# A change to a kernel

A Trainium2 kernel in raw Bass for eight cores. Each change is traced through the code before it is run; then its result is given, and at the end why.

## The inputs

From the reference program:

~~~python
kernel_name = 'mk_seq_postln_d1_jaxref_1024_d87385'
def setup_inputs(seed: int = 0):
    np.random.seed(seed)
    _w = jnp.asarray
    def _L0_attn_setup():
        import jax, jax.numpy as jnp
        import numpy as np
        SEQ_LEN = 2048
        DIM_EMB = 1024
        DIM_K = 1024
        DIM_V = 1024
        BATCH = 4
        key = jax.random.key(seed)
        kx, kq, kk, kv, ko = jax.random.split(key, 5)
        s = DIM_EMB ** (-0.5)
        return {'x': jax.random.normal(kx, (BATCH, SEQ_LEN, DIM_EMB), dtype=jnp.float32), 'Wq': jax.random.normal(kq, (DIM_EMB, DIM_K), dtype=jnp.float32) * s, 'Wk': jax.random.normal(kk, (DIM_EMB, DIM_K), dtype=jnp.float32) * s, 'Wv': jax.random.normal(kv, (DIM_EMB, DIM_V), dtype=jnp.float32) * s, 'Wo': jax.random.normal(ko, (DIM_V, DIM_V), dtype=jnp.float32) * DIM_V ** (-0.5)}
    _L0_attn_in = _L0_attn_setup()
    def _L0_ffn_setup():
        import jax, jax.numpy as jnp
        import numpy as np
        DIM = 1024
        HIDDEN = 3072
        SCALE = 1.0 / 127.0
        def _dequant(w_int, dtype):
            return w_int.astype(dtype) * jnp.asarray(SCALE, dtype)
        key = jax.random.key(seed)
        k_x, k_g, k_u, k_d = jax.random.split(key, 4)
        x = jax.random.normal(k_x, (4, 2048, DIM), dtype=jnp.float32)
        w_gate = jax.random.randint(k_g, (HIDDEN, DIM), -127, 128, dtype=jnp.int32)
        w_up = jax.random.randint(k_u, (HIDDEN, DIM), -127, 128, dtype=jnp.int32)
        w_down = jax.random.randint(k_d, (DIM, HIDDEN), -127, 128, dtype=jnp.int32)
        return {'x': x, 'w_gate': w_gate, 'w_up': w_up, 'w_down': w_down}
    _L0_ffn_in = _L0_ffn_setup()
    _d = {
        "L0_attn_x": _L0_attn_in["x"],
        "L0_attn_Wq": _L0_attn_in["Wq"],
        "L0_attn_Wk": _L0_attn_in["Wk"],
        "L0_attn_Wv": _L0_attn_in["Wv"],
        "L0_attn_Wo": _L0_attn_in["Wo"],
        "L0_ffn_w_gate": _L0_ffn_in["w_gate"],
        "L0_ffn_w_up": _L0_ffn_in["w_up"],
        "L0_ffn_w_down": _L0_ffn_in["w_down"],
    }
    _x0 = _d["L0_attn_x"]
    _d["L0_attn_x"] = jax.random.normal(jax.random.fold_in(jax.random.key(seed), 1), (16, 2048, 1024), dtype=_x0.dtype)
    del _x0
    return _d
~~~

## The kernel

This version passes the check below. Lines that stand in the diff are not repeated here, as marked.

~~~python
# ... lines 1 to 17 stand in the diff
H = 3072
NT = S // P
ND = D // P
NH = H // P
# ... lines 22 to 209 stand in the diff
    xt_d = nc.dram_tensor("xt", [SEQ_PER_CORE, NG, P, ND, 512], F32, kind="ExternalInput")
    wqt_d = nc.dram_tensor("wqt", [ND, P, D], F32, kind="ExternalInput")
    wkt_d = nc.dram_tensor("wkt", [ND, P, D], F32, kind="ExternalInput")
    wvt_d = nc.dram_tensor("wvt", [ND, P, D], F32, kind="ExternalInput")
    wo_d = nc.dram_tensor("wo", [ND, P, D], F32, kind="ExternalInput")
    wgu_d = nc.dram_tensor("wgu", [NH, P, 2, ND, P], I32, kind="ExternalInput")
    wdt_d = nc.dram_tensor("wdt", [NH // 4, P, 4, D], I32, kind="ExternalInput")
    out_d = nc.dram_tensor("out", [SEQ_PER_CORE, S, D], F32, kind="ExternalOutput")
# ... lines 218 to 496 stand in the diff
    nb = x.shape[0]
    xt = np.ascontiguousarray(x.reshape(nb, NG, 512, ND, P).transpose(0, 1, 4, 3, 2))
    wqt = np.ascontiguousarray(np.asarray(L0_attn_Wq, dtype=np.float32).T).reshape(ND, P, D)
    wkt = np.ascontiguousarray(np.asarray(L0_attn_Wk, dtype=np.float32).T).reshape(ND, P, D)
    wvt = np.ascontiguousarray(np.asarray(L0_attn_Wv, dtype=np.float32).T).reshape(ND, P, D)
    wo = np.ascontiguousarray(np.asarray(L0_attn_Wo, dtype=np.float32)).reshape(ND, P, D)
    wg = np.asarray(L0_ffn_w_gate, dtype=np.int32).reshape(NH, P, ND, P).transpose(0, 3, 2, 1)
    wu = np.asarray(L0_ffn_w_up, dtype=np.int32).reshape(NH, P, ND, P).transpose(0, 3, 2, 1)
# ... lines 505 to 511 stand in the diff
        in_maps.append({"x": x[q], "xt": xt[q], "wqt": wqt, "wkt": wkt, "wvt": wvt, "wo": wo,
                        "wgu": wgu, "wdt": wdt})
# ... lines 514 to 519 stand in the diff
~~~

## The check

Each version is built for the chip and then run in the instruction-level simulator with its race detector on. The run must end, and the outputs must be finite and agree with the reference within bounds. A version can fail by a data race, a semaphore race, a deadlock, NaN or inf, wrong values, a read of memory that it has not written, or a refusal by the build. The simulator fills memory that was never written with NaN and refuses most reads of bytes that still belong to an earlier tile. The race detector takes semaphore waits and drains, with what follows from them, as order. Queue order serves between TensorE's matmuls and transposes, except in the row-tile case below; on another engine it does not order a compute instruction's write after an earlier compute instruction's read, whatever the distance. It also counts as data races, when nothing orders them, two engines on one PSUM bank and 32-partition quadrant, reads included; two matmuls from different row tiles of one tiling mode into one bank and quadrant; and two Pool instructions in which different Q7 cores both read or both write the same 16 partitions, the cores being counted from each operand's start partition. A wait on an engine's compute instruction covers its earlier compute instructions. Most reads of SBUF or PSUM bytes last written under another tensor's name are refused, padding included.

## Change 1, to the kernel above

~~~diff
--- before.py
+++ after.py
@@ -1,17 +1,13 @@
-import bisect
 import numpy as np
-import ml_dtypes
 import concourse.bass as bass
 import concourse.mybir as mybir
 from concourse.bass_utils import run_bass_kernel_spmd
 F32 = mybir.dt.float32
 BF16 = mybir.dt.bfloat16
 I32 = mybir.dt.int32
-U8 = mybir.dt.uint8
 AF = mybir.ActivationFunctionType
 ALU = mybir.AluOpType
 AX = mybir.AxisListType
-NPBF = ml_dtypes.bfloat16
 P = 128
 S = 2048
 D = 1024
@@ -22,188 +18,22 @@
 NG = NT // 4
 SEQ_PER_CORE = 2
 N_CORES = 8
+NU = SEQ_PER_CORE * NT
+NB = SEQ_PER_CORE * NG
 INV_SQRT_DK = 1.0 / 32.0
 DEQ = 1.0 / 127.0
 EPS = 1e-5
-BLOCK_METHOD = {"pe": "tensor", "act": "scalar", "dve": "vector", "pool": "gpsimd", "sp": "sync"}
-class _Op:
-    __slots__ = ("i", "eng", "fn", "deps", "name", "flag", "dma_key", "sem_id", "val", "know")
-    def __init__(self, i, eng, fn, deps, name, dma_key):
-        self.i, self.eng, self.fn, self.deps, self.name, self.dma_key = i, eng, fn, deps, name, dma_key
-        self.flag = False
-        self.sem_id = None
-        self.val = None
-        self.know = None
-class Builder:
-    def __init__(self, nc):
-        self.nc = nc
-        self.ops = []
-        self.lw = {}
-        self.rd = {}
-        self.name_keys = {}
-        self.alias_deps = {}
-        self.coarse_keys = set()
-    @staticmethod
-    def _key_name(k):
-        return k[0] if isinstance(k, tuple) else k
-    def op(self, eng, fn, reads=(), writes=(), name="", dma_key=None):
-        i = len(self.ops)
-        deps = set()
-        for r in reads:
-            if r in self.lw:
-                deps.add(self.lw[r])
-        for w in writes:
-            if w in self.lw:
-                deps.add(self.lw[w])
-            for r_ in self.rd.get(w, ()):
-                deps.add(r_)
-            ad = self.alias_deps.get(self._key_name(w))
-            if ad:
-                deps |= ad
-        deps.discard(i)
-        o = _Op(i, eng, fn, deps, name, dma_key)
-        self.ops.append(o)
-        for r in reads:
-            self.rd.setdefault(r, []).append(i)
-            self.name_keys.setdefault(self._key_name(r), set()).add(r)
-        for w in writes:
-            self.lw[w] = i
-            self.rd[w] = []
-            self.name_keys.setdefault(self._key_name(w), set()).add(w)
-        return i
-    def dma(self, queue, fn, reads=(), writes=(), key=None, name="", coarse=False):
-        if key is None:
-            key = "dq_" + queue
-        if coarse:
-            self.coarse_keys.add(key)
-        return self.op(queue, fn, reads, writes, name, dma_key=key)
-    def pending_ops_of(self, tensor_name):
-        out = set()
-        for k in self.name_keys.get(tensor_name, ()):
-            if k in self.lw:
-                out.add(self.lw[k])
-            out.update(self.rd.get(k, ()))
-        return out
-    def add_alias_deps(self, tensor_name, dep_ops):
-        if dep_ops:
-            self.alias_deps.setdefault(tensor_name, set()).update(dep_ops)
-    def finalize_and_emit(self, final_wait_keys=()):
-        nc = self.nc
-        ops = self.ops
-        for o in ops:
-            last = {}
-            kept = set()
-            for d in o.deps:
-                p = ops[d]
-                if p.dma_key is not None:
-                    kept.add(d)
-                elif not (p.eng == o.eng and p.eng in ("pe", "sp")):
-                    last[p.eng] = max(d, last.get(p.eng, -1))
-            o.deps = kept | set(last.values())
-            for d in last.values():
-                ops[d].flag = True
-        eng_sems = {}
-        dma_sems = {}
-        for o in ops:
-            if o.dma_key is not None:
-                if o.dma_key not in dma_sems:
-                    dma_sems[o.dma_key] = nc.alloc_semaphore(name=("sd_" + str(o.dma_key))[:30])
-            elif o.flag and o.eng not in eng_sems:
-                eng_sems[o.eng] = nc.alloc_semaphore(name="se_" + o.eng)
-        eng_counts = {}
-        dma_counts = {}
-        for o in ops:
-            if o.dma_key is not None:
-                c = dma_counts.get(o.dma_key, 0) + 16
-                dma_counts[o.dma_key] = c
-                o.sem_id = ("d", o.dma_key)
-                o.val = c
-            elif o.flag:
-                c = eng_counts.get(o.eng, 0) + 1
-                eng_counts[o.eng] = c
-                o.sem_id = ("e", o.eng)
-                o.val = c
-        key_idx = {}
-        for o in ops:
-            if o.dma_key in self.coarse_keys:
-                key_idx.setdefault(o.dma_key, []).append(o.i)
-        def eff_val(p, oi):
-            if p.dma_key in self.coarse_keys:
-                return 16 * bisect.bisect_left(key_idx[p.dma_key], oi)
-            return p.val
-        last_on_eng = {}
-        for o in ops:
-            know = dict(last_on_eng.get(o.eng, {}))
-            for d in sorted(o.deps):
-                p = ops[d]
-                if p.sem_id is None:
-                    continue
-                v = eff_val(p, o.i)
-                if know.get(p.sem_id, 0) < v:
-                    know[p.sem_id] = v
-                for k, v2 in p.know.items():
-                    if know.get(k, 0) < v2:
-                        know[k] = v2
-            o.know = know
-            last_on_eng[o.eng] = know
-        ops_by_eng = {}
-        for o in ops:
-            ops_by_eng.setdefault(o.eng, []).append(o)
-        n_waits = [0]
-        def emit_for(eng_key):
-            def body(eng):
-                know = {}
-                for o in ops_by_eng[eng_key]:
-                    for d in sorted(o.deps):
-                        p = ops[d]
-                        if p.sem_id is None:
-                            continue
-                        v = eff_val(p, o.i)
-                        if know.get(p.sem_id, 0) >= v:
-                            continue
-                        sem = dma_sems[p.sem_id[1]] if p.sem_id[0] == "d" else eng_sems[p.sem_id[1]]
-                        eng.wait_ge(sem, v)
-                        n_waits[0] += 1
-                        know[p.sem_id] = v
-                        for k, v2 in p.know.items():
-                            if know.get(k, 0) < v2:
-                                know[k] = v2
-                    ins = o.fn(eng)
-                    if o.sem_id is not None:
-                        ins.then_inc(dma_sems[o.sem_id[1]] if o.sem_id[0] == "d" else eng_sems[o.sem_id[1]],
-                                     16 if o.sem_id[0] == "d" else 1)
-                    for k, v2 in o.know.items():
-                        if know.get(k, 0) < v2:
-                            know[k] = v2
-                if eng_key == "sp":
-                    for k in final_wait_keys:
-                        if k in dma_counts and know.get(("d", k), 0) < dma_counts[k]:
-                            eng.wait_ge(dma_sems[k], dma_counts[k])
-            return body
-        with nc.Block() as block:
-            keys = set(ops_by_eng) | ({"sp"} if final_wait_keys else set())
-            for eng_key in keys:
-                ops_by_eng.setdefault(eng_key, [])
-                getattr(block, BLOCK_METHOD[eng_key])(emit_for(eng_key))
-        return {"n_ops": len(ops), "n_waits": n_waits[0],
-                "n_by_eng": {k: len(v) for k, v in ops_by_eng.items()}}
-class Layout:
-    def __init__(self, nc, b):
-        self.nc = nc
-        self.b = b
-        avail = nc.sbuf_bytes_remaining - 1024
-        backing = nc.alloc_sbuf_tensor("backing", [P, avail], U8)
-        self.base = nc.lookup_mloc(backing).addr
-        self.size = avail
-        self.spans = []
-    def place(self, name, off, shape, dtype):
-        nbytes = int(np.prod(shape[1:])) * mybir.dt.size(dtype)
-        assert off % 32 == 0 and off + nbytes <= self.size, (name, off, nbytes, self.size)
-        for other, o2, n2 in self.spans:
-            if off < o2 + n2 and o2 < off + nbytes:
-                self.b.add_alias_deps(name, self.b.pending_ops_of(other))
-        self.spans.append((name, off, nbytes))
-        return self.nc.alloc_sbuf_tensor_at(name, list(shape), dtype, offset=self.base + off)
+KB = 1024
+NXR = 3
+NXT = 6
+NV = 17
+NW0 = 10
+def q_index(G, m):
+    return m if G == 0 else step_index(4 * (G - 1) + m // 2) + m % 2
+def step_index(u):
+    return 8 + 4 * min(u, NU - 4) + 2 * max(u - (NU - 4), 0)
+def v_index(u, h):
+    return step_index(u) + (2 if u < NU - 4 else 0) + h
 def build_program():
     nc = bass.Bass("TRN2", target_bir_lowering=False)
     x_d = nc.dram_tensor("x", [SEQ_PER_CORE, S, D], F32, kind="ExternalInput")
@@ -218,279 +48,410 @@
     y_dram = nc.dram_tensor("ydram", [SEQ_PER_CORE * S, D], F32, kind="Internal")
     ybf_dram = nc.dram_tensor("ybf", [SEQ_PER_CORE * S, D], BF16, kind="Internal")
     PS = nc.alloc_psum_tensor("PS", [P, 4096], F32)
-    def bank(k, width=512, n=1):
-        return PS[:, k * 512:k * 512 + (width if n == 1 else n * 512)], [f"K{k + i}" for i in range(n)]
-    b = Builder(nc)
-    lay = Layout(nc, b)
-    KB = 1024
-    identb = lay.place("identb", 0, [P, P], BF16)
-    maskb = lay.place("maskb", 256, [P, P], BF16)
-    nmax = lay.place("nmax", 512, [P, 2], F32)
-    rs = lay.place("rs", 544, [P, 4], F32)
-    ri = lay.place("ri", 576, [P, 4], F32)
-    mhalf = lay.place("mhalf", 608, [P, 1], F32)
-    stats = lay.place("stats", 640, [P, 2, 2, 6], F32)
-    mv = lay.place("mv", 736, [P, 2, 2], F32)
-    ve = lay.place("ve", 768, [P, 2], F32)
-    rstd = lay.place("rstd", 800, [P, 2], F32)
-    NXR = 3
-    xr = [lay.place(f"xr{i}", 2 * KB + 4 * KB * i, [P, D], F32) for i in range(NXR)]
-    sg = [lay.place(f"sg{i}", 14 * KB + 2 * KB * i, [P, 512], F32) for i in range(2)]
-    NW0 = 10
-    W = {}
-    def place_w(hc, off):
-        W[hc] = lay.place(f"w{hc}", off, [P, 2, ND, P], BF16)
-    for hc in range(NW0):
-        place_w(hc, 18 * KB + 4 * KB * hc)
+    avail = nc.sbuf_bytes_remaining - 1024
+    backing = nc.alloc_sbuf_tensor("backing", [P, avail], mybir.dt.uint8)
+    base = nc.lookup_mloc(backing).addr
+    def at(name, off, shape, dtype):
+        return nc.alloc_sbuf_tensor_at(name, list(shape), dtype, offset=base + off)
+    def bank(k, width=512):
+        return PS[:, k * 512:k * 512 + width]
+    identb = at("identb", 0, [P, P], BF16)
+    maskb = at("maskb", 256, [P, P], BF16)
+    nmax = at("nmax", 512, [P, 2], F32)
+    rs = at("rs", 544, [P, 4], F32)
+    ri = at("ri", 576, [P, 4], F32)
+    mhalf = at("mhalf", 608, [P, 1], F32)
+    stats = at("stats", 640, [P, 2, 2, 6], F32)
+    mv = at("mv", 736, [P, 2, 2], F32)
+    ve = at("ve", 768, [P, 2], F32)
+    rstd = at("rstd", 800, [P, 2], F32)
+    xr = [at(f"xr{i}", 2 * KB + 4 * KB * i, [P, D], F32) for i in range(NXR)]
+    sg = [at(f"sg{i}", 14 * KB + 2 * KB * i, [P, 512], F32) for i in range(2)]
     R = 58 * KB
-    A = lay.place("A", R, [P, ND, D], BF16)
-    B = lay.place("B", R + 16 * KB, [P, ND, D], BF16)
-    wq = [lay.place(f"wq{i}", R + 32 * KB + 2 * KB * i, [P, D], BF16) for i in range(ND)]
-    wk = [lay.place(f"wk{i}", R + 130 * KB + 2 * KB * i, [P, D], BF16) for i in range(ND)]
-    wv = [lay.place(f"wv{i}", R + 96 * KB + 2 * KB * i, [P, D], BF16) for i in range(ND)]
-    wo = [lay.place(f"wo{i}", R + 112 * KB + 2 * KB * i, [P, D], BF16) for i in range(ND)]
-    NXT = 6
-    xT = [lay.place(f"xT{i}", R + 48 * KB + 8 * KB * i, [P, ND, 512], BF16) for i in range(NXT)]
-    def cast_load(name, dst, src):
-        b.dma("pool", lambda e: e.dma_start(out=dst, in_=src), writes=[(name,)], key=name)
-    def load_xt(G):
-        sl = G % NXT
-        cast_load(f"xT{sl}", xT[sl][:], xt_d.ap()[G // NG, G % NG])
-    def load_w(hc):
-        cast_load(f"w{hc}", W[hc][:], wgu_d.ap()[hc])
-    for i in range(ND):
-        cast_load(f"wq{i}", wq[i][:], wqt_d.ap()[i])
-        cast_load(f"wk{i}", wk[i][:], wkt_d.ap()[i])
-    for i in range(ND):
-        cast_load(f"wv{i}", wv[i][:], wvt_d.ap()[i])
-        cast_load(f"wo{i}", wo[i][:], wo_d.ap()[i])
-    for G in range(NG):
-        load_xt(G)
-    b.op("pool", lambda e: e.memset(mhalf[:], -0.5), writes=[("mhalf",)])
-    b.op("pool", lambda e: e.memset(identb[:], 0.0), writes=[("identb",)])
-    b.op("pool", lambda e: e.affine_select(out=identb[:], in_=identb[:], compare_op=ALU.not_equal,
-                                           fill=1.0, base=0, pattern=[[-1, P]], channel_multiplier=1),
-         reads=[("identb",)], writes=[("identb",)])
-    b.op("pool", lambda e: e.memset(maskb[:], 0.0), writes=[("maskb",)])
-    b.op("pool", lambda e: e.affine_select(out=maskb[:], in_=maskb[:], compare_op=ALU.is_ge,
-                                           fill=-1e30, base=0, pattern=[[-1, P]], channel_multiplier=1),
-         reads=[("maskb",)], writes=[("maskb",)])
-    load_xt(4)
-    load_xt(5)
-    for hc in range(NW0):
-        load_w(hc)
-    def mm(out, lhsT, rhs, start, stop, reads, keys):
-        b.op("pe", lambda e: e.matmul(out, lhsT, rhs, start=start, stop=stop), reads=reads, writes=keys)
-    def weight_product(lw, lname, rw, rname, dst, dname, scale):
-        for half in range(2):
-            for kc in range(ND):
+    A = at("A", R, [P, ND, D], BF16)
+    B = at("B", R + 16 * KB, [P, ND, D], BF16)
+    wq = [at(f"wq{i}", R + 32 * KB + 2 * KB * i, [P, D], BF16) for i in range(ND)]
+    wk = [at(f"wk{i}", R + 130 * KB + 2 * KB * i, [P, D], BF16) for i in range(ND)]
+    wv = [at(f"wv{i}", R + 96 * KB + 2 * KB * i, [P, D], BF16) for i in range(ND)]
+    wo = [at(f"wo{i}", R + 112 * KB + 2 * KB * i, [P, D], BF16) for i in range(ND)]
+    xT = [at(f"xT{i}", R + 48 * KB + 8 * KB * i, [P, ND, 512], BF16) for i in range(NXT)]
+    qT = [at(f"qT{i}", R + 32 * KB + 8 * KB * i, [P, ND, 512], BF16) for i in range(2)]
+    V = [at(f"v{i}", R + 96 * KB + 2 * KB * i, [P, D], BF16) for i in range(NV)]
+    E = [at(f"E{i}", R + 130 * KB + 4 * KB * i, [P, S], BF16) for i in range(2)]
+    ET = [at(f"ET{i}", R + 138 * KB + 4 * KB * i, [P, NT, P], BF16) for i in range(2)]
+    w_off = ([18 * KB + 4 * KB * i for i in range(NW0)] + [R + 4 * KB * i for i in range(4)]
+             + [R + 64 * KB + 4 * KB * i for i in range(4)] + [R + 96 * KB + 4 * KB * i for i in range(6)])
+    W = [at(f"w{i}", w_off[i], [P, 2, ND, P], BF16) for i in range(NH)]
+    wd_off = [48, 56, 80, 88, 130, 138]
+    wd = [at(f"wd{j}", R + wd_off[j] * KB, [P, 4, D], BF16) for j in range(6)]
+    yT = [at(f"yT{i}", R + o * KB, [P, ND, 512], BF16) for i, o in enumerate((32, 120))]
+    hT = [at(f"h{i}", R + (16 * KB + KB * i if i < 16 else 40 * KB + KB * (i - 16)), [P, 512], BF16)
+          for i in range(NH)]
+    def sem(name):
+        return nc.alloc_semaphore(name=name)
+    wq_in = [sem(f"wq_in{i}") for i in range(ND)]
+    wk_in = [sem(f"wk_in{i}") for i in range(ND)]
+    wv_in = [sem(f"wv_in{i}") for i in range(ND)]
+    wo_in = [sem(f"wo_in{i}") for i in range(ND)]
+    xt_in = [sem(f"xt_in{i}") for i in range(NXT)]
+    w_in = [sem(f"w_in{i}") for i in range(NH)]
+    wd_in = [sem(f"wd_in{i}") for i in range(6)]
+    xr_in = [sem(f"xr_in{i}") for i in range(NXR)]
+    yt_in = [sem(f"yt_in{i}") for i in range(2)]
+    et_in = [sem(f"et_in{i}") for i in range(2)]
+    y_out = [sem(f"y_out{i}") for i in range(NXR)]
+    yb_out = [sem(f"yb_out{i}") for i in range(NXR)]
+    o_out = [sem(f"o_out{i}") for i in range(NXR)]
+    pe_wp = sem("pe_wp")
+    pe_proj = sem("pe_proj")
+    pe_sc = sem("pe_sc")
+    pe_att = sem("pe_att")
+    pe_gu = sem("pe_gu")
+    pe_dn = sem("pe_dn")
+    act_wp = sem("act_wp")
+    act_proj = sem("act_proj")
+    act_exp = sem("act_exp")
+    act_silu = sem("act_silu")
+    dve_wp = sem("dve_wp")
+    dve_nmax = sem("dve_nmax")
+    dve_ri = sem("dve_ri")
+    dve_res = sem("dve_res")
+    dve_st = sem("dve_st")
+    dve_mv = sem("dve_mv")
+    dve_nrm = sem("dve_nrm")
+    dve_h = sem("dve_h")
+    pool_const = sem("pool_const")
+    pool_ve = sem("pool_ve")
+    pool_rstd = sem("pool_rstd")
+    def y_stores(u):
+        return 16 * (u // NXR + 1)
+    def out_stores(v):
+        return 16 * (v // NXR + 1)
+    def pe_program(e):
+        for p in range(2):
+            lw, rw = (wq, wk) if p == 0 else (wv, wo)
+            l_in, r_in = (wq_in, wk_in) if p == 0 else (wv_in, wo_in)
+            for half in range(2):
+                for kc in range(ND):
+                    if half == 0:
+                        e.wait_ge(l_in[kc], 16)
+                        e.wait_ge(r_in[kc], 16)
+                    for i in range(4):
+                        for h in range(2):
+                            if kc == 0 and p + half > 0:
+                                e.wait_ge(dve_wp if h else act_wp, (2 * p + half - 1) * 4 + i + 1)
+                            c = (half * 4 + i) * P
+                            mm = e.matmul(bank(2 * i + h), lw[kc][:, c:c + P], rw[kc][:, h * 512:(h + 1) * 512],
+                                          start=kc == 0, stop=kc == ND - 1)
+                            if kc == ND - 1:
+                                mm.then_inc(pe_wp, 1)
+        def project_q(G, m):
+            n = q_index(G, m)
+            if m == 0:
+                e.wait_ge(xt_in[G % NXT], 16 * (G // NXT + 1))
+            if n == 0:
+                e.wait_ge(act_wp, 16)
+                e.wait_ge(dve_wp, 16)
+            if n >= 2:
+                e.wait_ge(act_proj, n - 1)
+            for dc in range(ND):
+                mm = e.matmul(bank(4 + (n + 1) % 2), A[:, dc, m * P:(m + 1) * P], xT[G % NXT][:, dc, :],
+                              start=dc == 0, stop=dc == ND - 1)
+            mm.then_inc(pe_proj, 1)
+        def project_v(u):
+            c = (u % 4) * P
+            for h in range(2):
+                n = v_index(u, h)
+                e.wait_ge(act_proj, n - 1)
+                for dc in range(ND):
+                    mm = e.matmul(bank(4 + (n + 1) % 2), xT[(u // 4) % NXT][:, dc, c:c + P],
+                                  B[:, dc, h * 512:(h + 1) * 512], start=dc == 0, stop=dc == ND - 1)
+                mm.then_inc(pe_proj, 1)
+        def scores(u):
+            s, t = divmod(u, NT)
+            g, j = divmod(t, 4)
+            q = qT[(u // 4) % 2]
+            e.wait_ge(act_proj, q_index(u // 4, ND - 1) + 1)
+            if u == 0:
+                e.wait_ge(pool_const, 2)
+            else:
+                e.wait_ge(act_exp, u)
+            for c in range(g + 1):
+                w = 512 if c < g else (j + 1) * P
+                for dc in range(ND):
+                    mm = e.matmul(bank(c, w), q[:, dc, j * P:(j + 1) * P], xT[(4 * s + c) % NXT][:, dc, 0:w],
+                                  start=dc == 0, stop=dc == ND - 1)
+                    if c == g and dc == 0:
+                        e.matmul(PS[:, c * 512 + j * P:c * 512 + (j + 1) * P], identb[:], maskb[:],
+                                 start=False, stop=False)
+            mm.then_inc(pe_sc, 1)
+        def attend(u):
+            s, t = divmod(u, NT)
+            e.wait_ge(et_in[u % 2], 16 * (u // 2 + 1))
+            e.wait_ge(act_proj, v_index(u, 1) + 1)
+            if u > 0:
+                e.wait_ge(dve_res, u)
+            for h in range(2):
+                for k in range(t + 1):
+                    mm = e.matmul(bank(6 + h), ET[u % 2][:, k, :], V[(s * NT + k) % NV][:, h * 512:(h + 1) * 512],
+                                  start=k == 0, stop=k == t)
+            mm.then_inc(pe_att, 1)
+        for m in range(ND):
+            project_q(0, m)
+        for u in range(NU):
+            if u // 4 + 1 < NB:
+                project_q(u // 4 + 1, 2 * (u % 4))
+                project_q(u // 4 + 1, 2 * (u % 4) + 1)
+            project_v(u)
+            scores(u)
+            if u > 0:
+                attend(u - 1)
+        attend(NU - 1)
+        for n in range(NB):
+            e.wait_ge(yt_in[n % 2], 16 * (n // 2 + 1))
+            for hc in range(NH):
+                g = n * NH + hc
+                if n == 0:
+                    e.wait_ge(w_in[hc], 16)
+                for k in range(2):
+                    if g < 2:
+                        e.wait_ge(act_exp, NU)
+                    else:
+                        e.wait_ge(dve_h if k else act_silu, g - 1)
+                    for dc in range(ND):
+                        mm = e.matmul(bank(2 * (hc % 2) + k), W[hc][:, k, dc, :], yT[n % 2][:, dc, :],
+                                      start=dc == 0, stop=dc == ND - 1)
+                    mm.then_inc(pe_gu, 1)
+            for i in range(4):
+                v = 4 * n + i
+                p0 = 4 + 2 * (v % 2)
+                e.wait_ge(dve_h, (n + 1) * NH)
+                if v < 2:
+                    e.wait_ge(dve_res, NU)
+                    e.wait_ge(act_proj, v_index(NU - 1, 1) + 1)
+                else:
+                    e.wait_ge(dve_res, NU + v - 1)
+                for hc in range(NH):
+                    if v == 0 and hc % 4 == 0:
+                        e.wait_ge(wd_in[hc // 4], 16)
+                    for h in range(2):
+                        mm = e.matmul(bank(p0 + h), hT[hc][:, i * P:(i + 1) * P],
+                                      wd[hc // 4][:, hc % 4, h * 512:(h + 1) * 512],
+                                      start=hc == 0, stop=hc == NH - 1)
+                mm.then_inc(pe_dn, 1)
+    def act_program(e):
+        for p in range(2):
+            dst = A if p == 0 else B
+            for half in range(2):
                 for i in range(4):
-                    for h in range(2):
-                        ap, kk = bank(2 * i + h)
-                        c = (half * 4 + i) * P
-                        mm(ap, lw[kc][:, c:c + P], rw[kc][:, h * 512:(h + 1) * 512], kc == 0, kc == ND - 1,
-                           [(f"{lname}{kc}",), (f"{rname}{kc}",)], kk)
+                    e.wait_ge(pe_wp, (2 * p + half) * 8 + 2 * i + 1)
+                    e.activation(dst[:, half * 4 + i, 0:512], bank(2 * i), AF.Copy,
+                                 scale=INV_SQRT_DK if p == 0 else 1.0).then_inc(act_wp, 1)
+        def evict(n, dst):
+            e.wait_ge(pe_proj, n + 1)
+            e.copy(dst, bank(4 + (n + 1) % 2)).then_inc(act_proj, 1)
+        for m in range(ND):
+            evict(q_index(0, m), qT[0][:, m, :])
+        for u in range(NU):
+            G = u // 4 + 1
+            if G < NB:
+                for m in (2 * (u % 4), 2 * (u % 4) + 1):
+                    evict(q_index(G, m), qT[G % 2][:, m, :])
+            for h in range(2):
+                evict(v_index(u, h), V[u % NV][:, h * 512:(h + 1) * 512])
+            es = u % 2
+            w = (u % NT + 1) * P
+            e.wait_ge(dve_nmax, u + 1)
+            if u >= 2:
+                e.wait_ge(et_in[es], 16 * (u // 2))
+            e.activation(E[es][:, 0:w], PS[:, 0:w], AF.Exp, bias=nmax[:, es:es + 1], scale=1.0,
+                         accum_out=rs[:, u % 4:u % 4 + 1]).then_inc(act_exp, 1)
+        for g in range(NB * NH):
+            e.wait_ge(pe_gu, 2 * g + 1)
+            if g >= 2:
+                e.wait_ge(dve_h, g - 1)
+            e.activation(sg[g % 2][:], bank(2 * (g % 2)), AF.Silu, scale=DEQ).then_inc(act_silu, 1)
+    def dve_program(e):
+        for p in range(2):
+            dst = A if p == 0 else B
+            for half in range(2):
+                for i in range(4):
+                    e.wait_ge(pe_wp, (2 * p + half) * 8 + 2 * i + 2)
+                    e.tensor_scalar_mul(dst[:, half * 4 + i, 512:1024], bank(2 * i + 1),
+                                        INV_SQRT_DK if p == 0 else 1.0).then_inc(dve_wp, 1)
+        def layernorm(r, L):
+            sl = L % 2
+            e.wait_ge(dve_res, L + 1)
+            e.bn_stats(stats[:, sl, 0, :], r[:, 0:512])
+            e.bn_stats(stats[:, sl, 1, :], r[:, 512:1024]).then_inc(dve_st, 1)
+            e.wait_ge(dve_st, L + 1)
+            if L >= 2:
+                e.wait_ge(pool_ve, L - 1)
+            e.bn_aggr(mv[:, sl, :], stats[:, sl, :, :].rearrange("p a c -> p (a c)")).then_inc(dve_mv, 1)
+            e.wait_ge(pool_rstd, L + 1)
+            e.tensor_scalar(r[:], r[:], mv[:, sl, 0:1], rstd[:, sl:sl + 1],
+                            ALU.subtract, ALU.mult).then_inc(dve_nrm, 1)
+        def attended(u):
+            r = xr[u % NXR]
+            q4 = u % 4
+            e.wait_ge(act_exp, u + 1)
+            e.reciprocal(ri[:, q4:q4 + 1], rs[:, q4:q4 + 1]).then_inc(dve_ri, 1)
+            e.wait_ge(pe_att, u + 1)
+            e.wait_ge(dve_ri, u + 1)
+            e.wait_ge(xr_in[u % NXR], 16 * (u // NXR + 1))
+            e.scalar_tensor_tensor(r[:], PS[:, 3072:4096], ri[:, q4:q4 + 1], r[:],
+                                   ALU.mult, ALU.add).then_inc(dve_res, 1)
+            layernorm(r, u)
+        for u in range(NU):
+            es = u % 2
+            e.wait_ge(pe_sc, u + 1)
+            if u >= 2:
+                e.wait_ge(act_exp, u - 1)
+            e.reduce_max(nmax[:, es:es + 1], PS[:, 0:(u % NT + 1) * P], axis=AX.X,
+                         negate=True).then_inc(dve_nmax, 1)
+            if u > 0:
+                attended(u - 1)
+        attended(NU - 1)
+        for n in range(NB):
+            for hc in range(NH):
+                g = n * NH + hc
+                e.wait_ge(pe_gu, 2 * g + 2)
+                e.wait_ge(act_silu, g + 1)
+                e.tensor_tensor(hT[hc][:], bank(2 * (g % 2) + 1), sg[g % 2][:], ALU.mult).then_inc(dve_h, 1)
             for i in range(4):
-                for h in range(2):
-                    ap, kk = bank(2 * i + h)
-                    o = dst[:, half * 4 + i, h * 512:(h + 1) * 512]
-                    key = (dname, half * 4 + i, h)
-                    if h == 0:
-                        b.op("act", lambda e, o=o, ap=ap: e.activation(o, ap, AF.Copy, scale=scale),
-                             reads=kk, writes=[key])
-                    else:
-                        b.op("dve", lambda e, o=o, ap=ap: e.tensor_scalar_mul(o, ap, scale),
-                             reads=kk, writes=[key])
-    weight_product(wq, "wq", wk, "wk", A, "A", INV_SQRT_DK)
-    weight_product(wv, "wv", wo, "wo", B, "B", 1.0)
-    qT = [lay.place(f"qT{i}", R + 32 * KB + 8 * KB * i, [P, ND, 512], BF16) for i in range(2)]
-    NV = 17
-    V = [lay.place(f"v{i}", R + 96 * KB + 2 * KB * i, [P, D], BF16) for i in range(NV)]
-    E = [lay.place(f"E{i}", R + 130 * KB + 4 * KB * i, [P, S], BF16) for i in range(2)]
-    ET = [lay.place(f"ET{i}", R + 138 * KB + 4 * KB * i, [P, NT, P], BF16) for i in range(2)]
-    proj_n = [0]
-    def proj_bank():
-        proj_n[0] += 1
-        return bank(4 + proj_n[0] % 2)
-    def project_q(G, m):
-        ap, kk = proj_bank()
-        sl = G % NXT
-        for dc in range(ND):
-            mm(ap, A[:, dc, m * P:(m + 1) * P], xT[sl][:, dc, :], dc == 0, dc == ND - 1,
-               [("A", dc, m // 4), (f"xT{sl}",)], kk)
-        o = qT[G % 2][:, m, :]
-        b.op("act", lambda e: e.copy(o, ap), reads=kk, writes=[(f"qT{G % 2}", m)])
-    def project_v(u):
-        G = u // 4
-        sl = G % NXT
-        vs = u % NV
-        c = (u % 4) * P
-        for h in range(2):
-            ap, kk = proj_bank()
-            for dc in range(ND):
-                mm(ap, xT[sl][:, dc, c:c + P], B[:, dc, h * 512:(h + 1) * 512], dc == 0, dc == ND - 1,
-                   [("B", dc, h), (f"xT{sl}",)], kk)
-            o = V[vs][:, h * 512:(h + 1) * 512]
-            b.op("act", lambda e, o=o, ap=ap: e.copy(o, ap), reads=kk, writes=[(f"v{vs}", h)])
-    def scores(u):
-        s, t = divmod(u, NT)
-        g, j = divmod(t, 4)
-        qs = (u // 4) % 2
-        for c in range(g + 1):
-            w = 512 if c < g else (j + 1) * P
-            sl = (4 * s + c) % NXT
-            ap, kk = bank(c, w)
-            for dc in range(ND):
-                mm(ap, qT[qs][:, dc, j * P:(j + 1) * P], xT[sl][:, dc, 0:w], dc == 0, dc == ND - 1,
-                   [(f"qT{qs}", dc), (f"xT{sl}",)], kk)
-                if c == g and dc == 0:
-                    mm(PS[:, c * 512 + j * P:c * 512 + (j + 1) * P], identb[:], maskb[:], False, False,
-                       [("identb",), ("maskb",)], kk)
-        wlen = (t + 1) * P
-        kk = [f"K{c}" for c in range(g + 1)]
-        es = u % 2
-        b.op("dve", lambda e: e.reduce_max(nmax[:, es:es + 1], PS[:, 0:wlen], axis=AX.X, negate=True),
-             reads=kk, writes=[("nmax", es)])
-        b.op("act", lambda e: e.activation(E[es][:, 0:wlen], PS[:, 0:wlen], AF.Exp, bias=nmax[:, es:es + 1],
-                                           scale=1.0, accum_out=rs[:, u % 4:u % 4 + 1]),
-             reads=kk + [("nmax", es)], writes=[(f"E{es}",), ("rs", u % 4)])
-        b.dma("sp", lambda e: e.dma_start_transpose(ET[es][:, 0:t + 1, :], E[es][:, 0:wlen]),
-              reads=[(f"E{es}",)], writes=[(f"ET{es}",)], key=f"ET{es}")
-    def layernorm(r, rname, sl):
-        for h in range(2):
-            b.op("dve", lambda e, h=h: e.bn_stats(stats[:, sl, h, :], r[:, h * 512:(h + 1) * 512]),
-                 reads=[(rname,)], writes=[("stats", sl, h)])
-        b.op("dve", lambda e: e.bn_aggr(mv[:, sl, :], stats[:, sl, :, :].rearrange("p a c -> p (a c)")),
-             reads=[("stats", sl, 0), ("stats", sl, 1)], writes=[("mv", sl)])
-        b.op("pool", lambda e: e.tensor_scalar_add(ve[:, sl:sl + 1], mv[:, sl, 1:2], EPS),
-             reads=[("mv", sl)], writes=[("ve", sl)])
-        b.op("pool", lambda e: e.tensor_tensor(rstd[:, sl:sl + 1], ve[:, sl:sl + 1], mhalf[:], ALU.pow),
-             reads=[("ve", sl), ("mhalf",)], writes=[("rstd", sl)])
-        b.op("dve", lambda e: e.tensor_scalar(r[:], r[:], mv[:, sl, 0:1], rstd[:, sl:sl + 1],
-                                              ALU.subtract, ALU.mult),
-             reads=[(rname,), ("mv", sl), ("rstd", sl)], writes=[(rname,)])
-    def attend(u):
-        s, t = divmod(u, NT)
-        es = u % 2
-        for h in range(2):
-            ap, kk = bank(6 + h)
-            for k in range(t + 1):
-                vs = (s * NT + k) % NV
-                mm(ap, ET[es][:, k, :], V[vs][:, h * 512:(h + 1) * 512], k == 0, k == t,
-                   [(f"ET{es}",), (f"v{vs}", h)], kk)
-        ap, kk = bank(6, n=2)
-        sl = u % NXR
-        q4 = u % 4
-        b.op("dve", lambda e: e.reciprocal(ri[:, q4:q4 + 1], rs[:, q4:q4 + 1]),
-             reads=[("rs", q4)], writes=[("ri", q4)])
-        b.op("dve", lambda e: e.scalar_tensor_tensor(xr[sl][:], ap, ri[:, q4:q4 + 1], xr[sl][:],
-                                                     ALU.mult, ALU.add),
-             reads=kk + [("ri", q4), (f"xr{sl}",)], writes=[(f"xr{sl}",)])
-        layernorm(xr[sl], f"xr{sl}", u % 2)
-        b.dma("sp", lambda e: e.dma_start(out=y_dram.ap()[u * P:(u + 1) * P, :], in_=xr[sl][:]),
-              reads=[(f"xr{sl}",)], writes=[("ydram", u)], key=f"yst{sl}")
-        b.dma("pool", lambda e: e.dma_start(out=ybf_dram.ap()[u * P:(u + 1) * P, :], in_=xr[sl][:]),
-              reads=[(f"xr{sl}",)], writes=[("ybf", u)], key=f"ybst{sl}")
-    def load_x(u):
-        s, t = divmod(u, NT)
-        sl = u % NXR
-        b.dma("sp", lambda e: e.dma_start(out=xr[sl][:], in_=x_d.ap()[s, t * P:(t + 1) * P, :]),
-              writes=[(f"xr{sl}",)], key=f"xr{sl}")
-    yT = {}
-    def load_yt(n):
-        sl = n % 2
-        b.dma("sp", lambda e: e.dma_start_transpose(yT[sl][:], ybf_dram.ap()[n * 512:(n + 1) * 512, :]),
-              reads=[("ybf", 4 * n + i) for i in range(4)], writes=[(f"yT{sl}",)], key=f"yT{sl}")
-    wd = {}
-    def load_wd(j):
-        cast_load(f"wd{j}", wd[j][:], wdt_d.ap()[j])
-    NU = SEQ_PER_CORE * NT
-    load_x(0)
-    for m in range(ND):
-        project_q(0, m)
-    for u in range(NU):
-        if u == NT:
-            load_xt(6)
-            load_xt(7)
+                v = 4 * n + i
+                r = xr[v % NXR]
+                p0 = 4 + 2 * (v % 2)
+                e.wait_ge(pe_dn, v + 1)
+                e.wait_ge(xr_in[v % NXR], 16 * (-(-(NU - v % NXR) // NXR) + v // NXR + 1))
+                e.scalar_tensor_tensor(r[:], PS[:, p0 * 512:p0 * 512 + 1024], DEQ * DEQ, r[:],
+                                       ALU.mult, ALU.add).then_inc(dve_res, 1)
+                layernorm(r, NU + v)
+    def pool_program(e):
+        for i in range(ND):
+            e.dma_start(out=wq[i][:], in_=wqt_d.ap()[i]).then_inc(wq_in[i], 16)
+            e.dma_start(out=wk[i][:], in_=wkt_d.ap()[i]).then_inc(wk_in[i], 16)
+        for i in range(ND):
+            e.dma_start(out=wv[i][:], in_=wvt_d.ap()[i]).then_inc(wv_in[i], 16)
+            e.dma_start(out=wo[i][:], in_=wo_d.ap()[i]).then_inc(wo_in[i], 16)
+        def load_xt(G):
+            e.dma_start(out=xT[G % NXT][:], in_=xt_d.ap()[G // NG, G % NG]).then_inc(xt_in[G % NXT], 16)
+        def load_w(hc):
+            e.dma_start(out=W[hc][:], in_=wgu_d.ap()[hc]).then_inc(w_in[hc], 16)
+        def load_wd(j):
+            e.dma_start(out=wd[j][:], in_=wdt_d.ap()[j]).then_inc(wd_in[j], 16)
+        for G in range(NG):
+            load_xt(G)
+        e.memset(mhalf[:], -0.5)
+        e.memset(identb[:], 0.0).then_inc(pool_const, 1)
+        e.wait_ge(pool_const, 1)
+        e.affine_select(out=identb[:], in_=identb[:], compare_op=ALU.not_equal, fill=1.0, base=0,
+                        pattern=[[-1, P]], channel_multiplier=1)
+        e.memset(maskb[:], 0.0)
+        e.affine_select(out=maskb[:], in_=maskb[:], compare_op=ALU.is_ge, fill=-1e30, base=0,
+                        pattern=[[-1, P]], channel_multiplier=1).then_inc(pool_const, 1)
+        load_xt(4)
+        load_xt(5)
+        for hc in range(NW0):
+            load_w(hc)
+        def norm_scale(L):
+            sl = L % 2
+            e.wait_ge(dve_mv, L + 1)
+            if L >= 2:
+                e.wait_ge(dve_nrm, L - 1)
+            e.tensor_scalar_add(ve[:, sl:sl + 1], mv[:, sl, 1:2], EPS).then_inc(pool_ve, 1)
+            e.wait_ge(pool_ve, L + 1)
+            e.tensor_tensor(rstd[:, sl:sl + 1], ve[:, sl:sl + 1], mhalf[:], ALU.pow).then_inc(pool_rstd, 1)
+        def attended(u):
+            norm_scale(u)
+            e.wait_ge(dve_nrm, u + 1)
+            e.dma_start(out=ybf_dram.ap()[u * P:(u + 1) * P, :], in_=xr[u % NXR][:]).then_inc(yb_out[u % NXR], 16)
+        for u in range(NU):
+            if u == NT:
+                e.wait_ge(pe_sc, NT)
+                load_xt(6)
+                load_xt(7)
+                for i in range(4):
+                    load_w(14 + i)
+            if u == NU - 4:
+                e.wait_ge(pe_proj, q_index(NB - 1, ND - 1) + 1)
+                for i in range(4):
+                    load_w(NW0 + i)
+            if u > 0:
+                attended(u - 1)
+        e.wait_ge(pe_sc, NU)
+        load_wd(0)
+        load_wd(1)
+        attended(NU - 1)
+        e.wait_ge(pe_att, NU)
+        for i in range(6):
+            load_w(18 + i)
+        for j in range(2, 6):
+            load_wd(j)
+        for v in range(NU):
+            norm_scale(NU + v)
+    def sp_program(e):
+        def load_x(u):
+            if u >= NXR:
+                e.wait_ge(y_out[u % NXR], y_stores(u - NXR))
+                e.wait_ge(yb_out[u % NXR], y_stores(u - NXR))
+            e.dma_start(out=xr[u % NXR][:], in_=x_d.ap()[u // NT, (u % NT) * P:(u % NT + 1) * P, :]
+                        ).then_inc(xr_in[u % NXR], 16)
+        def load_yt(n):
             for i in range(4):
-                place_w(14 + i, R + 64 * KB + 4 * KB * i)
-                load_w(14 + i)
-        if u == 28:
+                u = 4 * n + i
+                e.wait_ge(yb_out[u % NXR], y_stores(u))
+            e.dma_start_transpose(yT[n % 2][:], ybf_dram.ap()[n * 512:(n + 1) * 512, :]).then_inc(yt_in[n % 2], 16)
+        def transpose(u):
+            es = u % 2
+            e.wait_ge(act_exp, u + 1)
+            if u >= 2:
+                e.wait_ge(pe_att, u - 1)
+            t = u % NT
+            e.dma_start_transpose(ET[es][:, 0:t + 1, :], E[es][:, 0:(t + 1) * P]).then_inc(et_in[es], 16)
+        def store_y(u):
+            e.wait_ge(dve_nrm, u + 1)
+            e.dma_start(out=y_dram.ap()[u * P:(u + 1) * P, :], in_=xr[u % NXR][:]).then_inc(y_out[u % NXR], 16)
+        load_x(0)
+        for u in range(NU):
+            if u == NU - 4:
+                e.wait_ge(pe_sc, NU - 4)
+                load_yt(0)
+            if u + 1 < NU:
+                load_x(u + 1)
+            transpose(u)
+            if u > 0:
+                store_y(u - 1)
+        store_y(NU - 1)
+        for n in range(NB):
+            if n + 1 < NB:
+                if n == 0:
+                    e.wait_ge(pe_att, NU)
+                else:
+                    e.wait_ge(pe_gu, 2 * NH * n)
+                load_yt(n + 1)
             for i in range(4):
-                place_w(NW0 + i, R + 4 * KB * i)
-                load_w(NW0 + i)
-            yT[0] = lay.place("yT0", R + 32 * KB, [P, ND, 512], BF16)
-            load_yt(0)
-        if u + 1 < NU:
-            load_x(u + 1)
-        Gn = u // 4 + 1
-        if Gn < 2 * NG:
-            project_q(Gn, 2 * (u % 4))
-            project_q(Gn, 2 * (u % 4) + 1)
-        project_v(u)
-        scores(u)
-        if u > 0:
-            attend(u - 1)
-    for j in range(2):
-        wd[j] = lay.place(f"wd{j}", R + 48 * KB + 8 * KB * j, [P, 4, D], BF16)
-        load_wd(j)
-    attend(NU - 1)
-    for i in range(6):
-        place_w(18 + i, R + 96 * KB + 4 * KB * i)
-        load_w(18 + i)
-    for j in range(2, 6):
-        wd[j] = lay.place(f"wd{j}", R + (80 * KB + 8 * KB * (j - 2) if j < 4 else 130 * KB + 8 * KB * (j - 4)),
-                          [P, 4, D], BF16)
-        load_wd(j)
-    yT[1] = lay.place("yT1", R + 120 * KB, [P, ND, 512], BF16)
-    hT = [lay.place(f"h{i}", R + (16 * KB + KB * i if i < 16 else 40 * KB + KB * (i - 16)), [P, 512], BF16)
-          for i in range(NH)]
-    def gate_up(n):
-        ys = n % 2
-        for hc in range(NH):
-            for k in range(2):
-                ap, kk = bank(2 * (hc % 2) + k)
-                for dc in range(ND):
-                    mm(ap, W[hc][:, k, dc, :], yT[ys][:, dc, :], dc == 0, dc == ND - 1,
-                       [(f"w{hc}",), (f"yT{ys}",)], kk)
-            apg, kkg = bank(2 * (hc % 2))
-            apu, kku = bank(2 * (hc % 2) + 1)
-            sb = hc % 2
-            b.op("act", lambda e, apg=apg, sb=sb: e.activation(sg[sb][:], apg, AF.Silu, scale=DEQ),
-                 reads=kkg, writes=[(f"sg{sb}",)])
-            b.op("dve", lambda e, apu=apu, sb=sb, hc=hc: e.tensor_tensor(hT[hc][:], apu, sg[sb][:], ALU.mult),
-                 reads=kku + [(f"sg{sb}",)], writes=[(f"h{hc}",)])
-    def load_y(v):
-        sl = v % NXR
-        b.dma("sp", lambda e: e.dma_start(out=xr[sl][:], in_=y_dram.ap()[v * P:(v + 1) * P, :]),
-              reads=[("ydram", v)], writes=[(f"xr{sl}",)], key=f"xr{sl}")
-    def down(v):
-        s, t = divmod(v, NT)
-        c = (v % 4) * P
-        p0 = 4 + 2 * (v % 2)
-        for hc in range(NH):
-            for h in range(2):
-                ap, kk = bank(p0 + h)
-                mm(ap, hT[hc][:, c:c + P], wd[hc // 4][:, hc % 4, h * 512:(h + 1) * 512], hc == 0, hc == NH - 1,
-                   [(f"h{hc}",), (f"wd{hc // 4}",)], kk)
-        ap, kk = bank(p0, n=2)
-        sl = v % NXR
-        b.op("dve", lambda e: e.scalar_tensor_tensor(xr[sl][:], ap, DEQ * DEQ, xr[sl][:], ALU.mult, ALU.add),
-             reads=kk + [(f"xr{sl}",)], writes=[(f"xr{sl}",)])
-        layernorm(xr[sl], f"xr{sl}", v % 2)
-        b.dma("sp", lambda e: e.dma_start(out=out_d.ap()[s, t * P:(t + 1) * P, :], in_=xr[sl][:]),
-              reads=[(f"xr{sl}",)], key=f"ost{sl}")
-    NB = SEQ_PER_CORE * NG
-    for n in range(NB):
-        if n + 1 < NB:
-            load_yt(n + 1)
-        gate_up(n)
-        for i in range(4):
-            v = 4 * n + i
-            load_y(v)
-            down(v)
-    info = b.finalize_and_emit(final_wait_keys=[f"ost{i}" for i in range(NXR)])
-    return nc, info
+                v = 4 * n + i
+                sl = v % NXR
+                last = max(u for u in range(NU) if u % NXR == sl)
+                e.wait_ge(y_out[sl], y_stores(last))
+                e.wait_ge(yb_out[sl], y_stores(last))
+                e.wait_ge(y_out[v % NXR], y_stores(v))
+                if v >= NXR:
+                    e.wait_ge(o_out[sl], out_stores(v - NXR))
+                e.dma_start(out=xr[sl][:], in_=y_dram.ap()[v * P:(v + 1) * P, :]).then_inc(xr_in[sl], 16)
+                e.wait_ge(dve_nrm, NU + v + 1)
+                e.dma_start(out=out_d.ap()[v // NT, (v % NT) * P:(v % NT + 1) * P, :],
+                            in_=xr[sl][:]).then_inc(o_out[sl], 16)
+        for sl in range(NXR):
+            e.wait_ge(o_out[sl], out_stores(max(v for v in range(NU) if v % NXR == sl)))
+    with nc.Block() as block:
+        block.tensor(pe_program)
+        block.scalar(act_program)
+        block.vector(dve_program)
+        block.gpsimd(pool_program)
+        block.sync(sp_program)
+    return nc
 def kernel(L0_attn_x, L0_attn_Wq, L0_attn_Wk, L0_attn_Wv, L0_attn_Wo,
            L0_ffn_w_gate, L0_ffn_w_up, L0_ffn_w_down):
     x = np.ascontiguousarray(np.asarray(L0_attn_x, dtype=np.float32))
@@ -505,7 +466,7 @@
     wgu = np.ascontiguousarray(np.stack([wg, wu], axis=2))
     wdt = np.ascontiguousarray(np.asarray(L0_ffn_w_down, dtype=np.int32).T.reshape(NH // 4, 4, P, D)
                                .transpose(0, 2, 1, 3))
-    nc, info = build_program()
+    nc = build_program()
     in_maps = []
     for c in range(N_CORES):
         q = slice(c * SEQ_PER_CORE, (c + 1) * SEQ_PER_CORE)
@@ -514,6 +475,3 @@
     res = run_bass_kernel_spmd(nc, in_maps, core_ids=list(range(N_CORES)))
     out = np.concatenate([r["out"] for r in res.results], axis=0)
     return out.astype(np.float32)
-if __name__ == "__main__":
-    nc, info = build_program()
-    print("build ok:", info)
~~~

### Trace

1. Hunks in order.
 - Imports: `bisect`, `ml_dtypes`, `U8`, `NPBF` go.
 - The helper block: `_Op`, `Builder` and `Layout` go, and with them every generated wait. `NU`, `NB`, slot counts and `q_index`, `step_index`, `v_index` arrive.
 - `build_program`: the same buffers placed by `at` at fixed offsets, about 105 named semaphores, and five hand-written engine programs.
 - `kernel` and the tail: `nc = build_program()`, and the `__main__` stub goes.

2. Weight product, PE/ACT/DVE. Each half uses banks `2 * i + h`, all eight. `pe_wp` rises at kc=7 in order i,h, so bank 2i is ready at 8·(2p+half)+2i+1 and bank 2i+1 at +2, which are the two waits printed. Reuse waits `(2 * p + half - 1) * 4 + i + 1`: for p=0, half=1, i=0 that is 1, the first eviction. The last trip, p=1, half=1, i=3, waits 12. Each count agrees.

3. Projection numbering. q_index(0,m)=0..7; step_index(0)=8, so Q(1,0), Q(1,1)=8,9 and V(0)=10,11. At u=28: 8+112=120, and no Q, so V(28)=120,121; V(31,1)=127. Total 64+64=128, matching `v_index(NU - 1, 1) + 1`. The bank is 4+(n+1)%2, last used by n-2, evicted at count n-1, which is the wait. n=0 waits 16 on both weight-product counters, which clears banks 0 to 7.

4. Is a qT slot overwritten while scores still read it? Group G is evicted after `pe_proj`, which PE raises after scores of group G-2 in its own order. Closed. V slot 0 is rewritten at u=17; its last reader attend(15) is issued at PE trip 16. The eviction's `pe_proj` wait covers it.

5. Scores. u=0 waits `pool_const` 2; later trips wait `act_exp` u, and exp(u-1) waited `dve_nmax` u, so both readers of banks 0 to 3 are finished. xT arrival follows from project_q's wait; G=6 waits 32 on slot 0. Slots 0 and 1 are reloaded only after `e.wait_ge(pe_sc, NT)`, when sequence 0 is over.

6. E and ET. exp(u) waits `et_in` 16·(u//2), the transpose of u-2. transpose(u) waits `pe_att` u-1, attend(u-2). attend waits 16·(u//2+1). u=2 gives 16, 1, 32. For `rs`, exp(u) waits `dve_nmax` u+1, and DVE issued reciprocal(u-4) before that reduction. No stale use appears.

7. LayerNorm on DVE and Pool. Are same-engine hazards waited for? `dve_ri` separates reciprocal from its use; `dve_res` separates the sum from bn_stats; `dve_st` separates stats from bn_aggr; `pool_ve` separates `ve` from pow. For mv, L=2 waits `pool_ve` 1, and the earlier DVE normalise is covered by `dve_res`. `rstd` at L=2 waits `dve_nrm` 1. `mhalf` is covered because the `pool_ve` wait also covers earlier Pool work. All of these hold.

8. xr and DRAM. load_x(3) waits y_out[0] and yb_out[0] at 16. The second store on a slot cannot start before that, so no count mixes two DMAs. In the second phase the loader waits the last counts of both stores, then y_stores(v), then o_out. Slot 0 had 11 attention loads, and DVE waits 16·(11+0+1) for v=0. Agreed.

9. Aliased regions, in KiB from R.
 - w10 to w13 at 0 to 16 replace A after the last Q product, count `q_index(7,7)+1`.
 - w14 to w17 at 64 to 80 replace xT2, xT3 after scores(15).
 - yT0 at 32 replaces qT0 after scores(27); group 7 uses qT1.
 - wd0, wd1 at 48 to 64 wait `pe_sc` 32; w18 to w23, wd2 to wd5 and yT1 wait `pe_att` 32, which also implies the ET transposes landed.
 - h slots replace B and qT1 after `pe_gu`, which PE raises after all attention work.
 
 Nothing is read under a stale name.

10. FFN. Gate banks wait silu g-2 and up banks wait dve_h g-1. g<2 waits `act_exp` 32. yT reload for n+1 waits 48·n, the gate-ups through n-1. Down banks 4 to 7 wait `dve_res` NU+v-1, the sum for v-2. hT rewriting at n+1 follows `pe_gu`, issued after the downs of n. No bank is shared at once.

11. Deadlock? Pool stands at u=16 until scores(15), having already done attended(14). Scores(15) needs only work through attend(13). At u=28 it needs PE trip 27, with attended(26) done. SP's load_yt waits lie behind finished work. No cycle is visible.

12. Pool constants. The lines are `e.memset(identb[:], 0.0).then_inc(pool_const, 1)`, `e.wait_ge(pool_const, 1)`, then affine_select on identb. That pair is ordered. Next come `e.memset(maskb[:], 0.0)` and at once `e.affine_select(out=maskb[:], in_=maskb[:], ...)`. Does anything order these two? The memset has no increment, and no wait or drain stands between them. The old helper, which exempted only pe and sp from same-engine waits, generated one for this pair.

13. Could queue order serve? The check states queue order as order only between TensorE instructions. The Trainium skill's GPSIMD page says consecutive Pool instructions are no barrier between Q7 cores, though each core takes its own 16 partitions in turn. Both operands start at partition 0, so cores match and values would come out right in practice. That softens the hazard on silicon, but supplies no semaphore or drain to a detector that takes those as order. The read and rewrite of `maskb` follow an unordered write.

14. Weighing. The counters, slot reuse and aliasing trace clean. The one opening is `maskb`: memset and affine_select overlap on 128 partitions of 256 bytes with no edge, on every schedule. The forecast is a data race there. The remaining doubt is whether the detector accepts a same-core Pool write followed by a read as ordered; if so, the version should pass.

Verdict before the run: it fails with a data race (chance of passing: 32 in 100).

### Result

The version failed with a data race.

~~~text
RaceCondition: Single-core race (core 0)
READ(maskb_44) without proper synchronization with prior op WRITE(maskb_44) which is Pool instruction #44, but this READ is only synchronized with Pool instructions through #42.
Prior Instruction I-10627 :  PL Memset out=[dt.bfloat16@maskb_44_set:[[128, 128], [1, 128]]] mode=Const constant=0 
Current Instruction I-10628 :  PL TensorScalarAffineSelect out=[dt.bfloat16@maskb_44_set:[[128, 128], [1, 128]]] in=[R[Pool_val_-246811958_10629], dt.bfloat16@maskb_44_set:[[128, 128], [1, 128]]] base=0 pattern=[[-1, 128]] channel_multiplier=1 compare_op=AluOpType.is_ge fill_value=nan  update:S[pool_const]++1
~~~

## Trying a fix

Step 12 found this fault. Pool write #44 is the `maskb` memset, and I-10628 is the affine_select. Its sync through #42 is the `identb` memset that `pool_const` 1 covers. The repair puts both memsets before that counted wait, leaving the total of 2 unchanged.

~~~diff
--- before.py
+++ after.py
@@ -344,9 +344,9 @@
             load_xt(G)
         e.memset(mhalf[:], -0.5)
-        e.memset(identb[:], 0.0).then_inc(pool_const, 1)
+        e.memset(identb[:], 0.0)
+        e.memset(maskb[:], 0.0).then_inc(pool_const, 1)
         e.wait_ge(pool_const, 1)
         e.affine_select(out=identb[:], in_=identb[:], compare_op=ALU.not_equal, fill=1.0, base=0,
                         pattern=[[-1, P]], channel_multiplier=1)
-        e.memset(maskb[:], 0.0)
         e.affine_select(out=maskb[:], in_=maskb[:], compare_op=ALU.is_ge, fill=-1e30, base=0,
                         pattern=[[-1, P]], channel_multiplier=1).then_inc(pool_const, 1)
~~~

The wait for `pool_const` 1 now counts the `maskb` memset and covers the earlier `identb` memset, so both affine_selects follow their writes. The last affine_select still raises the count to 2, as PE expects, and no space changes. A recount of the DVE, Pool and DMA slot reuses finds no similar gap. The remaining risk is a second fault among the many hand-written counts that this early race hid. Chance of passing: 86 in 100.

The patched version passed the check.

The run confirms that this pair was the one fault the check had left to find; it proves no schedule beyond the check, and the patched version was not run on a chip. The patch cures the fault and keeps the whole change. It gives up little: the `identb` select now also waits for the `maskb` memset. A second increment and wait placed between the `maskb` lines, with PE's count raised to 3, would also serve.

## Why change 1 failed

The rule that decides the case, shown by the message, is that Pool queue order does not order a read after an earlier Pool write. Before the change the helper dropped same-engine dependencies only for `p.eng in ("pe", "sp")`, so a generated semaphore wait separated this pair.

Chip harm is not settled. Both operands start at partition 0, so each Q7 core reads what it wrote itself, while the GPSIMD page's measured stale read concerns different cores. Neither version was run on a chip.

The trace in hindsight. Step 12 decided it. Step 13 rightly noted that the cores match, but it went too far in saying that values would come out right in practice: matching cores alone do not show that, and no chip run tested it. The result settles step 14's doubt: the detector does not accept a same-core Pool write followed by a read as ordered. The patched version changes only how these constants are set up, and its run reported no fault in the other counters, slots and aliases.

To carry over. When generated semaphores are replaced by hand-written ones, check each pair of instructions on one engine other than TensorE, adjacent or not, where the second reads or rewrites what the first wrote, or rewrites what it read. Between two such compute instructions there must be a drain or a wait that covers the first, one-time constants included.
